# A change to a kernel

A Trainium2 kernel in raw Bass. Each change is traced through the code before it is run; then its result is given, and at the end why.

## The inputs

From the reference program:

~~~python
kernel_name = 'mk_perceiver_d1_seqx_r4_8da7d9'
~~~

The reference program's inputs, by name, type and shape:

~~~text
x: float32 [2, 256, 512]
ctx_512: float32 [2, 4096, 128]
L0_xattn_Wq: float32 [2048, 512]
L0_xattn_w_kc_q: float32 [16, 128, 384]
L0_xattn_w_kc_kv: float32 [16, 128, 128]
L0_xattn_W_qr: float32 [16, 384, 64]
L0_xattn_W_kr: float32 [16, 128, 64]
L0_xattn_Wo: float32 [512, 2048]
L0_attn_Wq: float32 [512, 512]
L0_attn_Wk: float32 [512, 512]
L0_attn_Wv: float32 [512, 512]
L0_attn_Wo: float32 [512, 512]
L0_ffn_wq_gate: int32 [1408, 512]
L0_ffn_s_gate: float32 [1408]
L0_ffn_wq_up: int32 [1408, 512]
L0_ffn_s_up: float32 [1408]
L0_ffn_wq_down: int32 [512, 1408]
L0_ffn_s_down: float32 [512]
~~~

## The kernel

This version passes the check below. Parts that the changes do not touch are left out, as marked.

~~~python
from contextlib import ExitStack
import numpy as np
import concourse.bass as bass
from concourse import mybir
F32 = mybir.dt.float32
F32R = mybir.dt.float32r
F16 = mybir.dt.float16
I32 = mybir.dt.int32
ALU = mybir.AluOpType
ACT = mybir.ActivationFunctionType
AX_X = mybir.AxisListType.X
P = 128
B, S, D = 2, 256, 512
NT = B * S // P
DC = D // P
H = 16
L = 4096
DCQ, R = 384, 64
QC = DCQ // P
CHUNK = 1024
NCH = L // CHUNK
HALF = 512
# ... lines 23 to 29 stand in the diff
HG = 4
EPS = 1e-5
ZERO_POINT = 128.0
PSCALE = 2.0 ** 14
EXP_BITS = 0x7F800000
EXP_ONE = 1 << 23
SPARE = 8
def build(nc, x, ctx_kv, wq_t, w_kcq, w_qr_t, w_kr_t, w_kckv, wo_t, cos_q, sin_q, cos_k, sin_k,
          w_mix, w_gu, w_dn, s_gu, s_dn, out):
    with ExitStack() as stack:
        def sem(name):
            return stack.enter_context(nc.semaphore(name))
        def sb(st, name, shape, dt=F32):
            return st.enter_context(nc.sbuf_tensor(name, shape, dt))
        ps_s = stack.enter_context(nc.psum_tensor("ps_s", [P, 4, HALF], F32))
        ps_t = stack.enter_context(nc.psum_tensor("ps_t", [P, 2, HALF], F32))
        ps_o = stack.enter_context(nc.psum_tensor("ps_o", [P, 2, HALF], F32))
        ident = sb(stack, "ident", [P, P])
        xres = sb(stack, "xres", [P, NT, D])
        arena = sb(stack, "arena", [P, 2 * H * B * S])
        qctx = arena[:, 0:H * B * S]
        wo_abs = arena[:, H * B * S:2 * H * B * S]
        kvr = sb(stack, "kvr", [P, B, L])
        stats = sb(stack, "stats", [P, NT, 6])
# ... lines 54 to 102 stand in the diff
            ynT = sb(st, "ynT", [P, 2, DC, P])
            fnT = sb(st, "fnT", [P, DC, TPH, P])
            qkv = sb(st, "qkv", [P, 2, 3, D])
# ... lines 106 to 108 left out
            wdn = sb(st, "wdn", [P, HC, D])
            gact = sb(st, "gact", [P, 2, S])
            hT = sb(st, "hT", [P, HC, S])
            sgu = sb(st, "sgu", [P, HC, 2])
# ... lines 113 to 123 stand in the diff
        const_ok = sem("const_ok")
        st_ln = sem("st_ln")
# ... lines 126 to 133 left out
        d_done = sem("d_done")
        c_done = sem("c_done")
        qhk_ok = sem("qhk_ok")
        g_ok = sem("g_ok")
        d_ok = sem("d_ok")
        qabs_ok = sem("qabs_ok")
        rope_mul = sem("rope_mul")
        qrope_ok = sem("qrope_ok")
        kmax_ok = sem("kmax_ok")
        kmax_all = sem("kmax_all")
        kexp_ok = sem("kexp_ok")
        krope = sem("krope")
        ktt_done = sem("ktt_done")
        kth_done = sem("kth_done")
        kt_done = sem("kt_done")
        knh_done = sem("knh_done")
        kn_done = sem("kn_done")
        s_done = sem("s_done")
        m_done = sem("m_done")
        exp_done = sem("exp_done")
        t_done = sem("t_done")
        hi_done = sem("hi_done")
        lo_done = sem("lo_done")
# ... lines 157 to 160 left out
        o_used = sem("o_used")
        ctx_half = sem("ctx_half")
        ctx_done = sem("ctx_done")
        qh_done = sem("qh_done")
        q_ready = sem("q_ready")
# ... lines 166 to 169 left out
        tr_ok = sem("tr_ok")
# ... lines 171 to 186 left out
        block = stack.enter_context(nc.Block())
        x_v = x.rearrange("b (u p) d -> p (b u) d", p=P)
# ... lines 189 to 195 stand in the diff
        def _(sp):
            def load_wq(h, i):
                sp.dma_start(wq_s[:, i, :, :].rearrange("p c k -> p (c k)"),
                             wq_t[bass.ds(h, 1), :, :].rearrange("h p n -> p (h n)")).then_inc(wq_in[i], 16)
            def load_wkcq(h, i):
                sp.dma_start(wkcq_s[:, i, :],
                             w_kcq[bass.ds(h, 1), :, :].rearrange("h p n -> p (h n)")).then_inc(wkcq_in[i], 16)
            def load_rest(h, i):
# ... lines 204 to 216 stand in the diff
                sp.wait_ge(b_done, h + 1)
# ... lines 218 to 224 stand in the diff
            sp.wait_ge(kt_done, 8 * B)
            sp.dma_start(wmix, w_mix).then_inc(wmix_in, 16)
            sp.wait_ge(ctx_done, SPARE + NQT)
            sp.wait_ge(pv_done, SPARE + 2 * NCHUNK)
            sp.dma_start(wdn[:, :, :].rearrange("p c n -> p (c n)").bitcast(I32), w_dn).then_inc(wdn_in, 16)
            sp.dma_start(sgu[:, :, :].rearrange("p c n -> p (c n)"), s_gu).then_inc(wdn_in, 16)
            sp.dma_start(sdn[:, :], s_dn.partition_broadcast(P)).then_inc(wdn_in, 16)
            sp.wait_ge(acc_done, 4)
# ... lines 233 to 241 left out
        def _(pool):
# ... lines 243 to 247 left out
            for s in (q_ready, ctx_done):
                pool.sem_inc(s, SPARE)
            def inverse_root(t0, n, done):
                pool.wait_ge(var_ok, done)
# ... lines 252 to 306 stand in the diff
                pool.wait_ge(s_done, SPARE + NCH * t - NCH)
                q = qctx[:, bass.ds(t * P, P)]
                nc.gpsimd.tensor_copy(q_hi[:, i, :], q).then_inc(qh_done, 1)
                pool.drain()
                nc.gpsimd.tensor_tensor(q_lo[:, i, :], q, q_hi[:, i, :].bitcast(F32),
                                        ALU.subtract).then_inc(q_ready, 1)
            def sum_chunks(t, i):
                pool.wait_ge(o_used, SPARE + t + 1)
                nc.gpsimd.tensor_tensor(osum[:, :, :], oscl[:, i, 0:2, :], oscl[:, i, 2:4, :],
                                        ALU.add).then_inc(ctx_half, 1)
                pool.drain()
# ... lines 318 to 350 stand in the diff
                    q = qkv[:, t % 2, 0, :].rearrange("p (h d) -> p h d", d=DK)[:, g * HG:(g + 1) * HG, :]
                    k = qkv[:, t % 2, 1, :].rearrange("p (k d) -> p k d", d=DK)
                    if t:
                        pool.wait_ge(mix_dve, MIX_STEPS * (t - 1) + MIX_FREE[g])
# ... lines 355 to 360 stand in the diff
                    s = mix[:, g * HG:(g + 1) * HG, :]
                    o = prod[:, 1 + n].rearrange("p h k d -> p h (k d)").rearrange("p h (d k) -> p h d k", k=H)
                    nc.gpsimd.tensor_tensor(o, s.unsqueeze(2).to_broadcast([P, HG, DK, H]),
                                            v.unsqueeze(1).to_broadcast([P, HG, DK, H]),
# ... lines 365 to 387 stand in the diff
            for c in range(DC):
                act.wait_ge(xnT_mm, c + 1)
                nc.scalar.copy(xnT[:, c, :], ps_s[:, c, :]).then_inc(xnT_ok, 1)
            def take_qhk(h, i):
                act.wait_ge(a_done, h + 1)
                nc.scalar.copy(qhk[:, i, :], ps_t[:, 0, :]).then_inc(qhk_ok, 1)
# ... lines 394 to 398 left out
            def take_qabs(h):
                act.wait_ge(c_done, h + 1)
                dst = qctx.rearrange("p (b c) -> p b c", b=B)[:, :, bass.ds(h * S, S)]
                nc.scalar.copy(dst, ps_o[:, 0, :].rearrange("p (b s) -> p b s", b=B)).then_inc(qabs_ok, 1)
# ... lines 403 to 405 left out
            with act.Fori(0, (H - 2) // 2) as pair:
                for h, i in ((2 * pair + 1, 1), (2 * pair + 2, 0)):
                    take_qhk(h + 1, 1 - i)
                    take_g_d(h, i)
# ... lines 410 to 422 stand in the diff
                nc.scalar.mul(pt_hi[:, j % 4, :], ps_t[:, j % 2, :], PSCALE).then_inc(hi_done, 1)
            def exponents(n, j):
                act.wait_ge(m_done, SPARE + n + 1)
                i, c = (j // NCH) % 2, j % NCH
                nc.scalar.activation(prob[:, j % 2, :],
                                     ps_s[:, 2 * (j % 2):2 * (j % 2) + 2, :].rearrange("p a c -> p (a c)"),
                                     ACT.Exp, bias=nmax[:, i, c:c + 1], scale=1.0,
                                     accum_out=rsum[:, i, c:c + 1]).then_inc(exp_done, 1)
            def weights_of_chunks(t, i):
                act.wait_ge(nrow_done, SPARE + t + 1)
                nc.scalar.activation(alpha[:, i, :], nmax[:, i, :], ACT.Exp, bias=nrow[:, i, :],
                                     scale=-1.0).then_inc(al_done, 1)
            def head(b, h, last):
                n0 = b * H * NSTEP + h * NSTEP
# ... lines 437 to 449 stand in the diff
            def take_t(n, dst):
                act.wait_ge(tr_done, n + 1)
                nc.scalar.copy(dst, ps_t[:, n % 2, :]).then_inc(tr_ok, 1)
# ... lines 453 to 478 left out
            def shift_gu(j):
                n = 2 * DC * P
                act.wait_ge(wgu_in[j], 16)
                w = wgu[:, j * n:(j + 1) * n]
                nc.scalar.activation(w, w.bitcast(I32), ACT.Copy, bias=-ZERO_POINT, scale=1.0).then_inc(wgu_ok, 1)
            def shift_down():
                act.wait_ge(wdn_in, 16 * 3)
                w = wdn[:, :, :].rearrange("p c n -> p (c n)")
                n = HC * D // 4
                for k in range(4):
                    v = w[:, k * n:(k + 1) * n]
                    nc.scalar.activation(v, v.bitcast(I32), ACT.Copy, bias=-ZERO_POINT, scale=1.0).then_inc(wdn_ok, 1)
            def silu_gate(p, j):
# ... lines 492 to 495 left out
                nc.scalar.activation(gact[:, n % 2, :], ps_s[:, n % 4, 0:S], ACT.Silu,
                                     scale=sgu[:, j, 0:1]).then_inc(gact_ok, 1)
            ctx_columns(0)
# ... lines 499 to 517 stand in the diff
                if j + 2 < HC:
                    shift_gu(j + 2)
# ... lines 520 to 527 left out
        def _(dve):
# ... lines 529 to 542 left out
            def q_rope(h, i):
                dve.wait_ge(b_done, h + 1)
                q = ps_s[:, 0:QC, :].rearrange("p c (b s) -> p c b s", b=B)
                o = qcos[:, i, :, :].rearrange("p c (b s) -> p c b s", b=B)
                nc.vector.tensor_tensor(o, q, cosq[:, :, :].unsqueeze(2).to_broadcast([P, QC, B, S]), ALU.mult)
                r = qrot[:, i, :, :].rearrange("p c (b s) -> p c b s", b=B)
                for dst, src, p0, p1 in ((0, 1, slice(0, P), slice(0, P)), (1, 0, slice(0, P), slice(0, P)),
                                         (2, 2, slice(0, P // 2), slice(P // 2, P)),
                                         (2, 2, slice(P // 2, P), slice(0, P // 2))):
                    sn = sinq[p1, dst, :]
# ... lines 553 to 576 stand in the diff
                                    ALU.mult).then_inc(kexp_ok, 1)
            dve.wait_ge(kexp_ok, 2)
            nc.vector.tensor_scalar(kexp[:, 2:3], kexp[:, 1:2], float(268 * EXP_ONE), None,
# ... lines 580 to 594 stand in the diff
                                               in1=pt_hi[:, j % 4, :], op0=ALU.mult,
                                               op1=ALU.subtract).then_inc(lo_done, 1)
            def chunk_maximum(n, j):
                dve.wait_ge(s_done, SPARE + n + 1)
                i, c = (j // NCH) % 2, j % NCH
                nc.vector.tensor_reduce(nmax[:, i, c:c + 1],
                                        ps_s[:, 2 * (j % 2):2 * (j % 2) + 2, :].rearrange("p a c -> p (a c)"),
                                        AX_X, ALU.max, negate=True).then_inc(m_done, 1)
# ... lines 603 to 605 left out
            def end_tile(t, i):
# ... lines 607 to 618 left out
                nc.vector.tensor_tensor(oscl[:, i, :, :], ps_o[:, i, :].rearrange("p (c d) -> p c d", c=NCH),
                                        weigh[:, i, :].unsqueeze(2).to_broadcast([P, NCH, P]),
                                        ALU.mult).then_inc(o_used, 1)
            def head(b, h, first, last):
                n0 = b * H * NSTEP + h * NSTEP
                t0 = b * H * TPH + h * TPH
                for j in range(NSTEP):
                    take_lo(2 * (n0 + j), 2 * j)
                    take_lo(2 * (n0 + j) + 1, 2 * j + 1)
                    if j == 0 and not first:
# ... lines 629 to 647 stand in the diff
                dve.wait_ge(acc_done, n + 1)
                nc.vector.tensor_tensor(xres[:, t, :], ps_o[:, n % 2, :], xres[:, t, :], ALU.add).then_inc(acc_used, 1)
                dve.wait_ge(acc_used, n + 1)
                nc.vector.bn_stats(stats[:, t, :], xres[:, t, :]).then_inc(st_ln, 1)
                dve.wait_ge(st_ln, 2 * NT + 2 * k + 1)
                nc.vector.bn_aggr(mv[:, t, :], stats[:, t, :]).then_inc(st_ln, 1)
                dve.wait_ge(st_ln, 2 * NT + 2 * k + 2)
                nc.vector.tensor_scalar(mv[:, t, 1:2], mv[:, t, 1:2], EPS, None, ALU.add).then_inc(var_ok, 1)
# ... lines 656 to 660 left out
            def mix_step(t, m):
# ... lines 662 to 667 left out
                if what == "mul":
# ... lines 669 to 674 left out
                    last = nc.vector.tensor_tensor(by_k, q.unsqueeze(2).to_broadcast([P, HG, H, DK]),
# ... lines 676 to 681 left out
                elif what == "mulv":
                    dve.wait_ge(mix_dve, done)
                    v = qkv[:, t % 2, 2, :].rearrange("p (k d) -> p d k", d=DK)
                    last = nc.vector.tensor_tensor(by_d, mix[:, heads, :].unsqueeze(2).to_broadcast([P, HG, DK, H]),
# ... lines 686 to 695 left out
            def gate_up(p, j):
                n = HC * p + j
                dve.wait_ge(gact_ok, n + 1)
                if p:
                    dve.wait_ge(acc_done, OUTS.index(("down", TPH - 1)) + 1)
                nc.vector.scalar_tensor_tensor(out=hT[:, j, :], in0=ps_s[:, n % 4, S:2 * S], scalar=sgu[:, j, 1:2],
                                               in1=gact[:, n % 2, :], op0=ALU.mult, op1=ALU.mult).then_inc(h_ok, 1)
            def finish(t):
                n = OUTS.index(("down", t))
                dve.wait_ge(acc_done, n + 1)
                if t:
                    dve.wait_ge(y_ok, t)
# ... lines 708 to 713 stand in the diff
                mix_step(0, m)
            layer_norm(2)
# ... lines 716 to 728 stand in the diff
            layer_norm(7)
            for j in range(HC):
                gate_up(1, j)
# ... lines 732 to 734 left out
        def _(pe):
# ... lines 736 to 773 left out
            def q_absorbed(h, i, first=False):
                pe.wait_ge(qrope_ok, h + 1)
                pe.wait_ge(g_ok, h + 1)
                if not first:
                    pe.wait_ge(qabs_ok, h)
                for c in range(QC):
                    last = nc.tensor.matmul(ps_o[:, 0, :], gmat[:, i, c, :], qcos[:, i, c, :],
                                            start=(c == 0), stop=(c == QC - 1))
                last.then_inc(c_done, 1)
# ... lines 783 to 798 left out
            fused_weights(H - 2, 0, H // 2)
            q_absorbed(H - 3, 1)
# ... lines 801 to 829 stand in the diff
                                                   ident[:, :])
                    last.then_inc(t_done, 1)
            def scores(j):
                i, c = (j // NCH) % 2, j % NCH
                for a in range(2):
                    o = ps_s[:, 2 * (j % 2) + a, :]
                    cols = slice(c * CHUNK + a * HALF, c * CHUNK + (a + 1) * HALF)
                    nc.tensor.matmul(o, q_hi[:, i, :], kt_hi[:, cols], start=True, stop=False)
                    nc.tensor.matmul(o, q_hi[:, i, :], kt_lo[:, cols], start=False, stop=False)
                    last = nc.tensor.matmul(o, q_lo[:, i, :], kt_hi[:, cols], start=False, stop=True)
                last.then_inc(s_done, 1)
            def weighed_keys(b, n, t, j):
                i, c = (j // NCH) % 2, j % NCH
                if c == 0:
                    pe.wait_ge(o_used, SPARE + t - 1)
                o = ps_o[:, i, c * P:(c + 1) * P]
                for u in range(2):
                    pe.wait_ge(lo_done, SPARE + 2 * n + u + 1)
                    for k in range(4):
# ... lines 849 to 856 stand in the diff
                    last.then_inc(pv_done, 1)
            def head(b, h, first, last):
# ... lines 859 to 879 stand in the diff
                head(b, H - 1, False, True)
            def turn(bank, src, ready, count):
# ... lines 882 to 885 left out
                for k in range(4):
                    last = nc.tensor.transpose(ps_t[:, n % 2, k * P:(k + 1) * P], src(k), ident[:, :])
                last.then_inc(tr_done, 1)
# ... lines 889 to 899 stand in the diff
                    last = nc.tensor.matmul(o, ctxT[:, h, :], wo_abs[:, h * D:(h + 1) * D],
# ... lines 901 to 925 left out
            def gate_up(p):
# ... lines 927 to 976 left out
             ("mulv", 0), ("sumv", 0), ("mulv", 2), ("sumv", 2), ("sumv", 1), ("sumv", 3)]
# ... lines 978 to 983 stand in the diff
            ("mix", 2), ("mix", 3), ("f", 2), ("f", 3)])
# ... lines 985 to 997 left out
def kernel(x, ctx_512, L0_xattn_Wq, L0_xattn_w_kc_q, L0_xattn_w_kc_kv, L0_xattn_W_qr, L0_xattn_W_kr,
# ... lines 999 to 1006 left out
    cos_q = cos.T[perm].reshape(QC, P, S).transpose(1, 0, 2).reshape(P, QC * S)
    sq = sin.T[perm].reshape(QC, P, S)
    sq = np.stack([sq[0], sq[1], np.concatenate([sq[2, P // 2:], sq[2, :P // 2]])])
    sin_q = sq.transpose(1, 0, 2).reshape(P, QC * S)
# ... lines 1011 to 1044 left out
~~~

## The check

Each version is built for the chip and then run in the instruction-level simulator with its race detector on. The run must end, and the outputs must be finite and agree with the reference within bounds. A version can fail by a data race, a semaphore race, a deadlock, NaN or inf, wrong values, a read of memory that it has not written, or a refusal by the build. The simulator fills memory that was never written with NaN and refuses most reads of bytes that still belong to an earlier tile.

## Change 1, to the kernel above

~~~diff
--- before.py
+++ after.py
@@ -23,7 +23,8 @@
 LB = L // P
 TPH = S // P
 NSTEP = NCH * TPH
-PIECE = 256
+PIECE = 512
+NP = L // PIECE
 HID = 1408
 HC = HID // P
 DK = D // H
@@ -54,49 +55,52 @@
         mv = sb(stack, "mv", [P, NT, 2])
         rstd = sb(stack, "rstd", [P, NT])
         mhalf = sb(stack, "mhalf", [P, NT])
-        kmax = sb(stack, "kmax", [P, H + 2])
+        kmax = sb(stack, "kmax", [P, NP + 2])
         kexp = sb(stack, "kexp", [P, 4], I32)
         kscale = kexp[:, 2:3].bitcast(F32)
         kunscale = kexp[:, 3:4].bitcast(F32)
-        with ExitStack() as st:
-            xn = sb(st, "xn", [P, NT, D])
-            xnT = sb(st, "xnT", [P, DC, B * S])
-            wq_s = sb(st, "wq_s", [P, 2, DC, P])
-            wkcq_s = sb(st, "wkcq_s", [P, 2, DCQ])
-            wqr_s = sb(st, "wqr_s", [R, 2, DCQ])
-            wkr_s = sb(st, "wkr_s", [R, 2, P])
-            wkckv_s = sb(st, "wkckv_s", [P, 2, P])
-            wot_s = sb(st, "wot_s", [P, 2, D])
-            cosq = sb(st, "cosq", [P, QC, S])
-            sinq = sb(st, "sinq", [P, QC, S])
-            cosk = sb(st, "cosk", [P, L])
-            sink = sb(st, "sink", [P, L])
-            krot = sb(st, "krot", [P, B, PIECE])
-            qhk = sb(st, "qhk", [P, 2, B * S])
-            gmat = sb(st, "gmat", [P, 2, QC, P])
-            qcos = sb(st, "qcos", [P, 2, QC, B * S])
-            qrot = sb(st, "qrot", [P, 2, QC, B * S])
-        with ExitStack() as st:
-            kn_hi = sb(st, "kn_hi", [P, B, L], F16)
-            kn_lo = sb(st, "kn_lo", [P, B, L], F16)
-            kn_raw = sb(st, "kn_raw", [P, CHUNK])
-            kt_hi = sb(st, "kt_hi", [P, L], F32R)
-            kt_lo = sb(st, "kt_lo", [P, L], F32R)
-            q_hi = sb(st, "q_hi", [P, 2, P], F32R)
-            q_lo = sb(st, "q_lo", [P, 2, P], F32R)
-            prob = sb(st, "prob", [P, 2, CHUNK])
-            pt_hi = sb(st, "pt_hi", [P, 4, HALF], F16)
-            pt_lo = sb(st, "pt_lo", [P, 4, HALF], F16)
-            nmax = sb(st, "nmax", [P, 2, NCH])
-            nrow = sb(st, "nrow", [P, 2, 1])
-            rsum = sb(st, "rsum", [P, 2, NCH])
-            alpha = sb(st, "alpha", [P, 2, NCH])
-            weigh = sb(st, "weigh", [P, 2, NCH])
-            junk = sb(st, "junk", [P, 2, NCH])
-            lsum = sb(st, "lsum", [P, 2, 1])
-            lrec = sb(st, "lrec", [P, 2, 1])
-            oscl = sb(st, "oscl", [P, 2, NCH, P])
-            osum = sb(st, "osum", [P, 2, P])
+        with ExitStack() as keys:
+            kn0_hi = sb(keys, "kn0_hi", [P, L], F16)
+            kn0_lo = sb(keys, "kn0_lo", [P, L], F16)
+            kn_raw = sb(keys, "kn_raw", [P, PIECE])
+            with ExitStack() as st:
+                cs_k = sb(st, "cs_k", [P, 2, 2, PIECE])
+                krot = sb(st, "krot", [P, B, PIECE])
+                xnT = sb(st, "xnT", [P, DC, B * S])
+                wq_s = sb(st, "wq_s", [P, 2, DC, P])
+                wkcq_s = sb(st, "wkcq_s", [P, 2, DCQ])
+                wqr_s = sb(st, "wqr_s", [R, 2, DCQ])
+                wkr_s = sb(st, "wkr_s", [R, 2, P])
+                wkckv_s = sb(st, "wkckv_s", [P, 2, P])
+                wot_s = sb(st, "wot_s", [P, 2, D])
+                cosq = sb(st, "cosq", [P, QC, S])
+                sinq = sb(st, "sinq", [P, QC, S])
+                qhk = sb(st, "qhk", [P, 2, B * S])
+                gmat = sb(st, "gmat", [P, 2, QC, P])
+                qcos = sb(st, "qcos", [P, 2, QC, B * S])
+                qrot = sb(st, "qrot", [P, 2, QC, B * S])
+                xn = qrot[:, :, :, :].rearrange("p i c s -> p (i c s)")[:, 0:NT * D]\
+                    .rearrange("p (t d) -> p t d", d=D)
+            with ExitStack() as st:
+                kt_hi = sb(st, "kt_hi", [P, L], F32R)
+                kt_lo = sb(st, "kt_lo", [P, L], F32R)
+                q_hi = sb(st, "q_hi", [P, 2, P], F32R)
+                q_lo = sb(st, "q_lo", [P, 2, P], F32R)
+                prob = sb(st, "prob", [P, 2, CHUNK])
+                pt_hi = sb(st, "pt_hi", [P, 4, HALF], F16)
+                pt_lo = sb(st, "pt_lo", [P, 4, HALF], F16)
+                nmax = sb(st, "nmax", [P, 2, NCH])
+                nrow = sb(st, "nrow", [P, 2, 1])
+                rsum = sb(st, "rsum", [P, 2, NCH])
+                alpha = sb(st, "alpha", [P, 2, NCH])
+                weigh = sb(st, "weigh", [P, 2, NCH])
+                junk = sb(st, "junk", [P, 2, NCH])
+                lsum = sb(st, "lsum", [P, 2, 1])
+                lrec = sb(st, "lrec", [P, 2, 1])
+                oscl = sb(st, "oscl", [P, 2, NCH, P])
+                osum = sb(st, "osum", [P, 2, P])
+                kn1_hi = sb(st, "kn1_hi", [P, L], F16)
+                kn1_lo = sb(st, "kn1_lo", [P, L], F16)
         with ExitStack() as st:
             ctxT = sb(st, "ctxT", [P, H, P])
             yn = sb(st, "yn", [P, 2, D])
@@ -113,11 +117,13 @@
             sdn = sb(st, "sdn", [P, D])
             dsc = sb(st, "dsc", [P, D])
             mixT = ctxT
+        kn_hi, kn_lo = (kn0_hi, kn1_hi), (kn0_lo, kn1_lo)
         wmix = kvr[:, :, :].rearrange("p b c -> p (b c)")
         wgu = arena[:, 0:HC * 2 * DC * P]
         x_in = sem("x_in")
         tab_in = sem("tab_in")
-        kv_in = sem("kv_in")
+        kv_in = [sem(f"kv_in{i}") for i in range(4)]
+        cs_in = [sem(f"cs_in{i}") for i in range(2)]
         wq_in = [sem(f"wq_in{i}") for i in range(2)]
         wkcq_in = [sem(f"wkcq_in{i}") for i in range(2)]
         wrest_in = [sem(f"wrest_in{i}") for i in range(2)]
@@ -189,7 +195,7 @@
         out_v = out.rearrange("b (u p) d -> p (b u) d", p=P)
         kv_v = ctx_kv.rearrange("b (p c) d -> p b (c d)", c=LB)
         NQT = B * H * TPH
-        KN_DONE = NCH + L // PIECE - 1
+        KN_DONE = B * NP
         NCHUNK = NQT * NCH
         T0 = 4 * H
         @block.sync
@@ -204,13 +210,20 @@
                 for dst, src in ((wqr_s, w_qr_t), (wkr_s, w_kr_t), (wkckv_s, w_kckv), (wot_s, wo_t)):
                     sp.dma_start(dst[:, i, :],
                                  src[bass.ds(h, 1), :, :].rearrange("h p n -> p (h n)")).then_inc(wrest_in[i], 16)
+            def load_turn(p, i):
+                for m, src in ((0, cos_k), (1, sin_k)):
+                    sp.dma_start(cs_k[:, i, m, :], src[:, bass.ds(p * PIECE, PIECE)]).then_inc(cs_in[i], 16)
             sp.dma_start(xres[:, :, :], x_v).then_inc(x_in, 16)
             load_wq(0, 0)
             load_wkcq(0, 0)
+            sp.dma_start(cosq[:, :, :].rearrange("p c s -> p (c s)"), cos_q).then_inc(tab_in, 16)
+            sp.dma_start(sinq[:, :, :].rearrange("p c s -> p (c s)"), sin_q).then_inc(tab_in, 16)
             load_rest(0, 0)
+            load_turn(0, 0)
             load_wq(1, 1)
             load_wkcq(1, 1)
             load_rest(1, 1)
+            load_turn(1, 1)
             def refill(h, i):
                 sp.wait_ge(a_done, h + 1)
                 load_wq(h + 2, i)
@@ -218,7 +231,12 @@
                 load_wkcq(h + 2, i)
                 sp.wait_ge(d_done, h + 1)
                 load_rest(h + 2, i)
-            with sp.Fori(0, (H - 2) // 2) as pair:
+            with sp.Fori(0, (NP - 2) // 2) as pair:
+                for h, i in ((2 * pair, 0), (2 * pair + 1, 1)):
+                    refill(h, i)
+                    sp.wait_ge(krope, 4 * (h + 1))
+                    load_turn(h + 2, i)
+            with sp.Fori((NP - 2) // 2, (H - 2) // 2) as pair:
                 refill(2 * pair, 0)
                 refill(2 * pair + 1, 1)
             sp.wait_ge(kn_done, KN_DONE)
@@ -252,55 +270,38 @@
                 nc.gpsimd.tensor_tensor(rstd[:, t0:t0 + n], mv[:, t0:t0 + n, 1], mhalf[:, 0:n],
                                         ALU.pow).then_inc(rstd_ok, 1)
             inverse_root(0, NT, 1)
-            def q_sum(h, i):
-                pool.wait_ge(rope_mul, h + 1)
-                nc.gpsimd.tensor_tensor(qcos[:, i, :, :], qcos[:, i, :, :], qrot[:, i, :, :],
-                                        ALU.add).then_inc(qrope_ok, 1)
-            def kv_rope(h):
-                at = h * PIECE
-                kv = kvr[:, :, bass.ds(at, PIECE)]
+            def kv_rope(p, i, k):
+                pool.wait_ge(cs_in[i], 32 * k)
+                kv = kvr[:, :, bass.ds(p * PIECE, PIECE)]
                 halves = kv.rearrange("p b (k a d) -> p b k a d", a=2, d=P // 2)
                 rot = krot[:, :, :].rearrange("p b (k a d) -> p b k a d", a=2, d=P // 2)
-                sn = sink[:, bass.ds(at, PIECE)].rearrange("p (k a d) -> p k a d", a=2, d=P // 2)
+                sn = cs_k[:, i, 1, :].rearrange("p (k a d) -> p k a d", a=2, d=P // 2)
                 for a in range(2):
                     nc.gpsimd.tensor_tensor(rot[:, :, :, a, :], halves[:, :, :, 1 - a, :],
                                             sn[:, :, a, :].unsqueeze(1).to_broadcast([P, B, PIECE // P, P // 2]),
                                             ALU.mult).then_inc(krope, 1)
                 pool.drain()
-                nc.gpsimd.tensor_tensor(kv, kv, cosk[:, bass.ds(at, PIECE)].unsqueeze(1).to_broadcast([P, B, PIECE]),
+                nc.gpsimd.tensor_tensor(kv, kv, cs_k[:, i, 0, :].unsqueeze(1).to_broadcast([P, B, PIECE]),
                                         ALU.mult).then_inc(krope, 1)
                 pool.drain()
                 nc.gpsimd.tensor_tensor(kv, kv, krot[:, :, :], ALU.add).then_inc(krope, 1)
-            q_sum(0, 0)
-            pool.wait_ge(kv_in, 16 * 3)
-            kv_rope(0)
-            with pool.Fori(0, (H - 2) // 2) as pair:
-                for h, i in ((2 * pair + 1, 1), (2 * pair + 2, 0)):
-                    q_sum(h, i)
-                    pool.wait_ge(krope, 4 * h)
-                    kv_rope(h)
-            q_sum(H - 1, 1)
-            pool.wait_ge(krope, 4 * (H - 1))
-            kv_rope(H - 1)
-            pool.wait_ge(kmax_ok, H + 1)
-            nc.gpsimd.partition_all_reduce(kmax[:, H + 1:H + 2], kmax[:, H:H + 1], P,
+                pool.drain()
+            with pool.Fori(0, NP // 2) as pair:
+                for q in range(4):
+                    pool.wait_ge(kv_in[q], 16)
+                kv_rope(2 * pair, 0, pair + 1)
+                kv_rope(2 * pair + 1, 1, pair + 1)
+            pool.wait_ge(kmax_ok, NP + 1)
+            nc.gpsimd.partition_all_reduce(kmax[:, NP + 1:NP + 2], kmax[:, NP:NP + 1], P,
                                            bass.bass_isa.ReduceOp.max).then_inc(kmax_all, 1)
-            pool.wait_ge(krope, 4 * H)
-            pool.wait_ge(c_done, H)
-            pool.wait_ge(qabs_ok, H)
-            pool.wait_ge(d_ok, H)
-            def split_keys(b, c0, n):
-                cols = bass.ds(c0, n)
-                if isinstance(c0, int):
-                    nc.gpsimd.tensor_scalar(kn_raw[:, 0:n], kvr[:, b, cols], kscale, None,
-                                            ALU.mult).then_inc(knh_done, 1)
-                else:
-                    nc.gpsimd.tensor_tensor(kn_raw[:, 0:n], kvr[:, b, cols], kscale.to_broadcast([P, n]),
-                                            ALU.mult).then_inc(knh_done, 1)
+            def split_keys(b, p):
+                cols = bass.ds(p * PIECE, PIECE)
+                nc.gpsimd.tensor_tensor(kn_raw[:, :], kvr[:, b, cols], kscale.to_broadcast([P, PIECE]),
+                                        ALU.mult).then_inc(knh_done, 1)
                 pool.drain()
-                nc.gpsimd.tensor_copy(kn_hi[:, b, cols], kn_raw[:, 0:n]).then_inc(knh_done, 1)
+                nc.gpsimd.tensor_copy(kn_hi[b][:, cols], kn_raw[:, :]).then_inc(knh_done, 1)
                 pool.drain()
-                nc.gpsimd.tensor_tensor(kn_lo[:, b, cols], kn_raw[:, 0:n], kn_hi[:, b, cols],
+                nc.gpsimd.tensor_tensor(kn_lo[b][:, cols], kn_raw[:, :], kn_hi[b][:, cols],
                                         ALU.subtract).then_inc(kn_done, 1)
                 pool.drain()
             def split_query(t, i):
@@ -318,33 +319,28 @@
                 nc.gpsimd.tensor_tensor(qctx[:, bass.ds(t * P, P)], osum[:, 0, :], osum[:, 1, :],
                                         ALU.add).then_inc(ctx_done, 1)
                 pool.wait_ge(ctx_done, SPARE + t + 1)
-            for b in range(B):
-                t0 = b * H * TPH
-                split_query(t0, 0)
-                if b == 0:
-                    pool.wait_ge(kexp_ok, 4)
-                    for c in range(NCH):
-                        split_keys(0, c * CHUNK, CHUNK)
-                split_query(t0 + 1, 1)
-                if b:
-                    sum_chunks(t0 - 1, 1)
-                split_query(t0 + 2, 0)
-                sum_chunks(t0, 0)
-                with pool.Fori(0, (H * TPH - 4) // 2) as pair:
-                    split_query(t0 + 2 * pair + 3, 1)
-                    sum_chunks(t0 + 2 * pair + 1, 1)
-                    split_query(t0 + 2 * pair + 4, 0)
-                    sum_chunks(t0 + 2 * pair + 2, 0)
-                    if b == 0:
-                        split_keys(1, pair * PIECE, PIECE)
-                t = t0 + H * TPH - 3
-                split_query(t + 2, 1)
-                sum_chunks(t, 1)
-                sum_chunks(t + 1, 0)
-                if b == 0:
-                    split_keys(1, L - 2 * PIECE, 2 * PIECE)
+            pool.wait_ge(kexp_ok, 4)
+            with pool.Fori(0, NP) as p:
+                split_keys(0, p)
+            pool.wait_ge(d_done, H)
+            split_query(0, 0)
+            split_query(1, 1)
+            pool.wait_ge(c_done, H)
+            pool.wait_ge(qabs_ok, H)
+            with pool.Fori(0, NP) as p:
+                split_query(2 * p + 2, 0)
+                sum_chunks(2 * p, 0)
+                split_query(2 * p + 3, 1)
+                sum_chunks(2 * p + 1, 1)
+                split_keys(1, p)
+            with pool.Fori(NP, NQT // 2 - 1) as pair:
+                split_query(2 * pair + 2, 0)
+                sum_chunks(2 * pair, 0)
+                split_query(2 * pair + 3, 1)
+                sum_chunks(2 * pair + 1, 1)
+            sum_chunks(NQT - 2, 0)
             sum_chunks(NQT - 1, 1)
-            def mix_products(t):
+            def mix_qk(t):
                 for n, g in enumerate((1, 3)):
                     if n == 0:
                         pool.wait_ge(qkv_ok, t + 1)
@@ -355,6 +351,7 @@
                     nc.gpsimd.tensor_tensor(prod[:, 1 + n], q.unsqueeze(2).to_broadcast([P, HG, H, DK]),
                                             k.unsqueeze(1).to_broadcast([P, HG, H, DK]),
                                             ALU.mult).then_inc(mix_pool, 1)
+            def mix_v(t):
                 for n, g in enumerate((1, 3)):
                     v = qkv[:, t % 2, 2, :].rearrange("p (k d) -> p d k", d=DK)
                     pool.wait_ge(mix_dve, MIX_STEPS * t + MIX_SUM[g])
@@ -365,23 +362,26 @@
                                             ALU.mult).then_inc(mix_pool, 1)
             inverse_root(0, 1, 2)
             inverse_root(1, 1, 3)
-            mix_products(0)
+            mix_qk(0)
+            mix_v(0)
             inverse_root(2, 1, 4)
-            mix_products(1)
+            mix_qk(1)
+            mix_v(1)
             inverse_root(3, 1, 5)
+            mix_qk(2)
             inverse_root(0, 1, 6)
             inverse_root(1, 1, 7)
-            mix_products(2)
-            mix_products(3)
+            mix_v(2)
+            mix_qk(3)
+            mix_v(3)
             inverse_root(2, 1, 8)
             inverse_root(3, 1, 9)
         @block.scalar
         def _(act):
-            act.dma_start(cosq[:, :, :].rearrange("p c s -> p (c s)"), cos_q).then_inc(tab_in, 16)
-            act.dma_start(sinq[:, :, :].rearrange("p c s -> p (c s)"), sin_q).then_inc(tab_in, 16)
-            act.dma_start(kvr[:, :, :], kv_v).then_inc(kv_in, 16)
-            act.dma_start(cosk[:, :], cos_k).then_inc(kv_in, 16)
-            act.dma_start(sink[:, :], sin_k).then_inc(kv_in, 16)
+            act.wait_ge(x_in, 16)
+            for q in range(4):
+                cols = slice(q * L // 4, (q + 1) * L // 4)
+                act.dma_start(kvr[:, :, cols], kv_v[:, :, cols]).then_inc(kv_in[q], 16)
             for s in (exp_done, hi_done, al_done):
                 act.sem_inc(s, SPARE)
             act.wait_ge(const_ok, 2)
@@ -410,13 +410,15 @@
                     take_qabs(h - 1)
             take_g_d(H - 1, 1)
             take_qabs(H - 2)
+            def key_columns(b, g):
+                act.wait_ge(ktt_done, 8 * b + g + 1)
+                nc.scalar.copy(kt_hi[:, g * HALF:(g + 1) * HALF], ps_t[:, g % 2, :]).then_inc(kth_done, 1)
+            act.wait_ge(krope, 4 * NP)
+            for g in range(4):
+                key_columns(0, g)
             take_qabs(H - 1)
-            act.wait_ge(qrope_ok, H)
-            act.wait_ge(krope, 4 * H)
-            def key_columns(b):
-                for g in range(8):
-                    act.wait_ge(ktt_done, 8 * b + g + 1)
-                    nc.scalar.copy(kt_hi[:, g * HALF:(g + 1) * HALF], ps_t[:, g % 2, :]).then_inc(kth_done, 1)
+            for g in range(4, 8):
+                key_columns(0, g)
             def take_hi(u, j):
                 act.wait_ge(t_done, SPARE + u + 1)
                 act.wait_ge(pv_done, SPARE + u - 3)
@@ -437,13 +439,15 @@
                 for j in range(NSTEP):
                     take_hi(2 * (n0 + j), 2 * j)
                     take_hi(2 * (n0 + j) + 1, 2 * j + 1)
-                    if not (last and j == NSTEP - 1):
+                    if not (last and b == B - 1 and j == NSTEP - 1):
                         exponents(n0 + j + 1, j + 1)
+                    if last and b < B - 1 and j in KEY_STEPS:
+                        key_columns(b + 1, 2 * (j - KEY_STEPS[0]))
+                        key_columns(b + 1, 2 * (j - KEY_STEPS[0]) + 1)
                     if j % NCH == NCH - 1:
                         weights_of_chunks(b * H * TPH + h * TPH + j // NCH, j // NCH)
+            exponents(0, 0)
             for b in range(B):
-                key_columns(b)
-                exponents(b * H * NSTEP, 0)
                 with act.Fori(0, H - 1) as h:
                     head(b, h, False)
                 head(b, H - 1, True)
@@ -499,19 +503,19 @@
             ctx_columns(1)
             take_xT(0)
             take_qkv(0)
+            shift_down()
             ctx_columns(2)
             take_xT(1)
             take_qkv(1)
             ctx_columns(3)
             take_xT(2)
             take_qkv(2)
-            shift_down()
             take_mixT(0)
+            shift_gu(0)
             take_mixT(1)
+            shift_gu(1)
             take_xT(3)
             take_qkv(3)
-            shift_gu(0)
-            shift_gu(1)
             take_fT(0)
             take_fT(1)
             for j in range(HC):
@@ -553,24 +557,27 @@
                     last = nc.vector.tensor_tensor(r[p0, dst, :, :], q[p1, src, :, :],
                                                    sn.unsqueeze(1).to_broadcast([sn.shape[0], B, S]), ALU.mult)
                 last.then_inc(rope_mul, 1)
-            def largest_key(h):
-                dve.wait_ge(krope, 4 * (h + 1))
-                nc.vector.tensor_reduce(kmax[:, bass.ds(h, 1)], kvr[:, :, bass.ds(h * PIECE, PIECE)],
+                dve.wait_ge(rope_mul, h + 1)
+                nc.vector.tensor_tensor(qcos[:, i, :, :], qcos[:, i, :, :], qrot[:, i, :, :],
+                                        ALU.add).then_inc(qrope_ok, 1)
+            def largest_key(p):
+                dve.wait_ge(krope, 4 * (p + 1))
+                nc.vector.tensor_reduce(kmax[:, bass.ds(p, 1)], kvr[:, :, bass.ds(p * PIECE, PIECE)],
                                         mybir.AxisListType.XY, ALU.max,
                                         apply_absolute_value=True).then_inc(kmax_ok, 1)
             dve.wait_ge(tab_in, 32)
             q_rope(0, 0)
-            with dve.Fori(0, (H - 2) // 2) as pair:
-                for h, i in ((2 * pair + 1, 1), (2 * pair + 2, 0)):
-                    q_rope(h, i)
-                    largest_key(h - 1)
-            q_rope(H - 1, 1)
-            largest_key(H - 2)
-            largest_key(H - 1)
-            dve.wait_ge(kmax_ok, H)
-            nc.vector.tensor_reduce(kmax[:, H:H + 1], kmax[:, 0:H], AX_X, ALU.max).then_inc(kmax_ok, 1)
+            with dve.Fori(0, NP // 2) as pair:
+                q_rope(2 * pair + 1, 1)
+                largest_key(2 * pair)
+                q_rope(2 * pair + 2, 0)
+                largest_key(2 * pair + 1)
+            dve.wait_ge(kmax_ok, NP)
+            nc.vector.tensor_reduce(kmax[:, NP:NP + 1], kmax[:, 0:NP], AX_X, ALU.max).then_inc(kmax_ok, 1)
+            q_rope(NP + 1, 1)
+            q_rope(NP + 2, 0)
             dve.wait_ge(kmax_all, 1)
-            nc.vector.tensor_scalar(kexp[:, 0:1], kmax[:, H + 1:H + 2].bitcast(I32), EXP_BITS, None,
+            nc.vector.tensor_scalar(kexp[:, 0:1], kmax[:, NP + 1:NP + 2].bitcast(I32), EXP_BITS, None,
                                     ALU.bitwise_and).then_inc(kexp_ok, 1)
             dve.wait_ge(kexp_ok, 1)
             nc.vector.tensor_scalar(kexp[:, 1:2], kexp[:, 0:1], float(15 * EXP_ONE), -1.0, ALU.max,
@@ -580,15 +587,15 @@
                                     ALU.add).then_inc(kexp_ok, 1)
             nc.vector.tensor_scalar(kexp[:, 3:4], kexp[:, 1:2], -1.0, -float(14 * EXP_ONE), ALU.mult,
                                     ALU.add).then_inc(kexp_ok, 1)
-            dve.wait_ge(kexp_ok, 4)
-            dve.wait_ge(qrope_ok, H)
-            dve.wait_ge(c_done, H)
-            def key_columns(b):
-                for g in range(8):
-                    dve.wait_ge(kth_done, 8 * b + g + 1)
-                    cols = slice(g * HALF, (g + 1) * HALF)
-                    nc.vector.tensor_tensor(kt_lo[:, cols], ps_t[:, g % 2, :], kt_hi[:, cols].bitcast(F32),
-                                            ALU.subtract).then_inc(kt_done, 1)
+            with dve.Fori(NP // 2 + 1, (H - 2) // 2) as pair:
+                q_rope(2 * pair + 1, 1)
+                q_rope(2 * pair + 2, 0)
+            q_rope(H - 1, 1)
+            def key_columns(b, g):
+                dve.wait_ge(kth_done, 8 * b + g + 1)
+                cols = slice(g * HALF, (g + 1) * HALF)
+                nc.vector.tensor_tensor(kt_lo[:, cols], ps_t[:, g % 2, :], kt_hi[:, cols].bitcast(F32),
+                                        ALU.subtract).then_inc(kt_done, 1)
             def take_lo(u, j):
                 dve.wait_ge(hi_done, SPARE + u + 1)
                 nc.vector.scalar_tensor_tensor(out=pt_lo[:, j % 4, :], in0=ps_t[:, j % 2, :], scalar=PSCALE,
@@ -629,19 +636,23 @@
                         end_tile(t0 - 1, 1)
                     if j == NCH:
                         end_tile(t0, 0)
-                    if not (last and j >= NSTEP - 2):
+                    if not (last and b == B - 1 and j >= NSTEP - 2):
                         chunk_maximum(n0 + j + 2, j + 2)
                     if j % NCH == 1:
                         row_maximum(t0 + j // NCH, j // NCH)
+                    if last and b < B - 1 and j in KEY_STEPS:
+                        key_columns(b + 1, 2 * (j - KEY_STEPS[0]))
+                        key_columns(b + 1, 2 * (j - KEY_STEPS[0]) + 1)
+            for g in range(8):
+                key_columns(0, g)
+            chunk_maximum(0, 0)
+            chunk_maximum(1, 1)
             for b in range(B):
-                key_columns(b)
-                chunk_maximum(b * H * NSTEP, 0)
-                chunk_maximum(b * H * NSTEP + 1, 1)
-                head(b, 0, True, False)
+                head(b, 0, b == 0, False)
                 with dve.Fori(1, H - 1) as h:
                     head(b, h, False, False)
                 head(b, H - 1, False, True)
-                end_tile((b + 1) * H * TPH - 1, 1)
+            end_tile(NQT - 1, 1)
             def layer_norm(k):
                 kind, t = NORMS[k]
                 n = OUTS.index(("out", t) if kind == "x" else ("mix", t))
@@ -708,6 +719,7 @@
                 nc.vector.tensor_tensor(dsc[:, :], ps_o[:, n % 2, :], sdn[:, :], ALU.mult).then_inc(acc_used, 1)
                 dve.wait_ge(acc_used, n + 1)
                 nc.vector.tensor_tensor(xres[:, t, :], dsc[:, :], xres[:, t, :], ALU.add).then_inc(y_ok, 1)
+            h_next = 0
             layer_norm(0)
             layer_norm(1)
             for m in range(MIX_STEPS):
@@ -716,13 +728,18 @@
             for m in range(MIX_STEPS):
                 mix_step(1, m)
             layer_norm(3)
+            for m in range(MIX_STEPS // 2):
+                mix_step(2, m)
             layer_norm(4)
             layer_norm(5)
             dve.wait_ge(wdn_in, 16 * 3)
-            for m in range(2 * MIX_STEPS):
+            for m in range(MIX_STEPS // 2, 2 * MIX_STEPS):
                 mix_step(2 + m // MIX_STEPS, m % MIX_STEPS)
-                if m % 2 and m // 2 < HC:
-                    gate_up(0, m // 2)
+                if m % 3 != 1 and h_next < HC:
+                    gate_up(0, h_next)
+                    h_next += 1
+            for j in range(h_next, HC):
+                gate_up(0, j)
             finish(0)
             finish(1)
             layer_norm(6)
@@ -801,29 +818,29 @@
             q_wide(H - 1, 1, H // 2)
             fused_weights(H - 1, 1, H // 2)
             q_absorbed(H - 2, 0)
-            q_absorbed(H - 1, 1)
-            pe.wait_ge(krope, 4 * H)
+            def key_columns(b, g):
+                for k in range(4):
+                    blk = 4 * g + k
+                    last = nc.tensor.transpose(ps_t[:, g % 2, k * P:(k + 1) * P],
+                                               kvr[:, b, blk * P:(blk + 1) * P], ident[:, :])
+                last.then_inc(ktt_done, 1)
+            pe.wait_ge(krope, 4 * NP)
             pe.wait_ge(qhk_ok, H)
             pe.wait_ge(g_ok, H)
-            pe.wait_ge(rope_mul, H)
-            pe.wait_ge(d_ok, H)
-            pe.wait_ge(qabs_ok, H)
-            def key_columns(b):
-                for g in range(8):
-                    if b and g < 2:
-                        pe.wait_ge(lo_done, SPARE + 2 * b * H * NSTEP)
-                    if g >= 2:
-                        pe.wait_ge(kt_done, 8 * b + g - 1)
-                    for k in range(4):
-                        blk = 4 * g + k
-                        last = nc.tensor.transpose(ps_t[:, g % 2, k * P:(k + 1) * P],
-                                                   kvr[:, b, blk * P:(blk + 1) * P], ident[:, :])
-                    last.then_inc(ktt_done, 1)
-                pe.wait_ge(kt_done, 8 * (b + 1))
-            def transposes(n, j):
+            for g in range(4):
+                if g >= 2:
+                    pe.wait_ge(kt_done, g - 1)
+                key_columns(0, g)
+            q_absorbed(H - 1, 1)
+            for g in range(4, 8):
+                pe.wait_ge(kt_done, g - 1)
+                key_columns(0, g)
+            def transposes(n, j, keys=None):
                 pe.wait_ge(exp_done, SPARE + n + 1)
                 for u in range(2):
                     pe.wait_ge(lo_done, SPARE + 2 * n + u - 1)
+                    if keys is not None:
+                        pe.wait_ge(kt_done, keys + u)
                     for k in range(4):
                         c0 = (4 * u + k) * P
                         last = nc.tensor.transpose(ps_t[:, u, k * P:(k + 1) * P], prob[:, j % 2, c0:c0 + P],
@@ -849,8 +866,8 @@
                         blk = c * (CHUNK // P) + 4 * u + k
                         hi = pt_hi[:, (2 * j + u) % 4, k * P:(k + 1) * P]
                         lo = pt_lo[:, (2 * j + u) % 4, k * P:(k + 1) * P]
-                        v_hi = kn_hi[:, b, blk * P:(blk + 1) * P]
-                        v_lo = kn_lo[:, b, blk * P:(blk + 1) * P]
+                        v_hi = kn_hi[b][:, blk * P:(blk + 1) * P]
+                        v_lo = kn_lo[b][:, blk * P:(blk + 1) * P]
                         nc.tensor.matmul(o, hi, v_hi, start=(u == 0 and k == 0), stop=False)
                         nc.tensor.matmul(o, hi, v_lo, start=False, stop=False)
                         last = nc.tensor.matmul(o, lo, v_hi, start=False, stop=(u == 1 and k == 3))
@@ -859,21 +876,34 @@
                 n0 = b * H * NSTEP + h * NSTEP
                 t0 = b * H * TPH + h * TPH
                 for j in range(NSTEP):
-                    transposes(n0 + j, j)
-                    if not (last and j >= NSTEP - 2):
+                    before = 2 * (j - KEY_STEPS[0])
+                    turned = last and b < B - 1 and before > 0
+                    transposes(n0 + j, j, 8 * (b + 1) + before - 1 if turned else None)
+                    if not (last and b == B - 1 and j >= NSTEP - 2):
                         if (j + 2) % NCH == 0:
                             pe.wait_ge(q_ready, SPARE + t0 + (j + 2) // NCH + 1)
+                        if last and b < B - 1 and j >= NSTEP - 2:
+                            pe.wait_ge(kt_done, 8 * (b + 1) + 2 * (j - NSTEP + 3))
+                        if first and j < 2:
+                            pe.wait_ge(kt_done, 8 * b + 2 * (j + 3))
                         scores(j + 2)
+                    if last and b < B - 1 and j in KEY_STEPS:
+                        for u in range(2):
+                            pe.wait_ge(lo_done, SPARE + 2 * (n0 + j) + u + 1)
+                            key_columns(b + 1, before + u)
                     if first and j < NCH:
-                        pe.wait_ge(kn_done, j + 1 if b == 0 else KN_DONE)
+                        pe.wait_ge(kn_done, 2 * (j + 1) if b == 0 else KN_DONE)
                     weighed_keys(b, n0 + j, t0 + j // NCH, j)
+            pe.wait_ge(rope_mul, H)
+            pe.wait_ge(kt_done, 2)
+            pe.wait_ge(q_ready, SPARE + 1)
+            scores(0)
+            pe.wait_ge(kt_done, 4)
+            scores(1)
+            pe.wait_ge(qabs_ok, H)
+            pe.wait_ge(d_ok, H)
+            pe.wait_ge(kt_done, 8)
             for b in range(B):
-                key_columns(b)
-                pe.wait_ge(q_ready, SPARE + b * H * TPH + 1)
-                if b:
-                    pe.wait_ge(exp_done, SPARE + b * H * NSTEP)
-                scores(0)
-                scores(1)
                 head(b, 0, True, False)
                 with pe.Fori(1, H - 1) as h:
                     head(b, h, False, False)
@@ -889,11 +919,13 @@
             def ready_out(n):
                 if n >= 2:
                     pe.wait_ge(acc_used, n - 1)
+                else:
+                    pe.wait_ge(o_used, SPARE + NQT - 1 + n)
                 return ps_o[:, n % 2, :]
             def context_out(t):
                 for g in range(4):
                     turn(("ctx", t, g), lambda k: qctx[:, ctx_tile(t, 4 * g + k):ctx_tile(t, 4 * g + k) + P],
-                         ctx_done, SPARE + NQT)
+                         ctx_done, SPARE + NQT // B * (t // TPH + 1))
                 pe.wait_ge(tr_ok, BANKS.index(("ctx", t, 3)) + 1)
                 o = ready_out(OUTS.index(("out", t)))
                 for h in range(H):
@@ -978,6 +1010,7 @@
 MIX_STEPS = len(MIX_ORDER)
 MIX_SUM = {g: MIX_ORDER.index(("sum", g)) + 1 for g in range(4)}
 MIX_FREE = {g: MIX_ORDER.index(("sumv", g)) + 1 for g in range(4)}
+KEY_STEPS = range(3, 7)
 BANKS = ([("ctx", 0, g) for g in range(4)] + [("ctx", 1, g) for g in range(4)] + [("x", 0)]
          + [("ctx", 2, g) for g in range(4)] + [("x", 1)] + [("ctx", 3, g) for g in range(4)]
          + [("x", 2), ("mix", 0), ("mix", 1), ("x", 3), ("f", 0), ("f", 1),
~~~

### Trace

1. Hunks in order.
- Constants: PIECE 256→512, NP = 8; kmax becomes [P, 10].
- Allocation: kn0_hi/kn0_lo/kn_raw in an outer scope; cs_k [P,2,2,512] replaces cosk/sink; xn becomes a view of qrot; kn1 stays in the attention scope.
- Semaphores: kv_in ×4, cs_in ×2; KN_DONE = 16.
- SP: tables, `load_turn`, two refill loops.
- Pool: kv_rope per piece, q_sum removed, new split order, mix_products divided.
- ACT: quartered kvr load, interleaved key_columns, shift_down/shift_gu moved.
- DVE: q sum added, loops re-cut, key_columns inside the last head of batch 0, mix(2) begun early, gate_up spread.
- PE: key_columns, scores and waits re-cut; ready_out and context_out waits; KEY_STEPS = 3..6.

2. Space. Persistent buffers: 512 + 8192 + 65536 + 32768 + about 216 = 107224 bytes. Keys add 18432, giving 125656. The projection scope adds 74752 (200408); the attention scope adds 72888 (198544). The Trainium skill gives about 208 KiB = 212992 usable, so both fit.

3. Overlays, as offsets after the keys. kt_hi 0–16384 lies over cs_k, krot and part of xnT. kt_lo 16384–32768 lies over xnT, wq, wkcq, wqr, wkr, wkckv. q_hi/q_lo lie on wot slot 0, prob on wot/cosq/sinq, pt_hi on qhk, pt_lo on gmat and qcos, kn1 on qcos/qrot. Does an early write meet a late reader?
- ACT writes kt_hi after `act.wait_ge(krope, 4 * NP)` = 32, the last kv_rope add, and after ktt_done, which PE raises behind all q_wide and fused_weights. The skill says matmuls complete in program order, so xnT and the weights are finished.
- q_hi follows `pool.wait_ge(d_done, H)`.
- pt_lo, nmax and prob follow t_done or s_done, both behind q_absorbed(15).
- kn1 follows `c_done, H`; q_absorbed(15) waited qrope_ok 16, the last qrot read.

No overlay is open.

4. xn as a qrot view: 2048 of 3072 floats. q_rope(0,0) writes qrot only after b_done 1, from PE work behind the xn transposes. Closed.

5. Rope pieces. `load_turn(h + 2, i)` follows krope ≥ 4(h+1), the completion of that piece. SP's first loop has 3 trips, loading pieces 2..7; 0 and 1 are preloaded. Pool waits cs_in[i] ≥ 32·k for k = 1..4, with one load outstanding per semaphore. Both DMAs of a load are required in full. The four kv_in are each waited at 16. Removed krope waits are replaced by `pool.drain()`. Could SP stall PE? Within Pool's rope loop krope depends only on kvr and cs_k, and load_turn(h+2) only on d_done(h+1), so no cycle appears.

6. DVE q_rope: 0; then 1..8 with largest_key 0..7; 9, 10; 11..14; 15. All 16 are covered. The added sum waits `rope_mul, h + 1` for its own products. Rewriting qcos slot i at h+2 needs b_done(h+3); the printed tail places q_absorbed(h) ahead of q_wide(h+2). kmax_ok reaches 8, then 9, which Pool awaits. Is kscale written before split_keys? Pool waits kexp_ok 4. kunscale reaches later DVE use through kn_done and pv_done.

7. Start of attention. PE key_columns g=0,1 use ps_t after qhk_ok and g_ok 16; g≥2 waits kt_done ≥ g−1. Where d lies in PSUM is on left-out lines. The d_ok wait now comes before head but after the key transposes; the old placing cannot settle it, and the printed waits fit a bank of ps_o. scores(0) waits rope_mul 16, kt_done 2 and q_ready SPARE+1; scores(1) kt_done 4; head kt_done 8. Tiles 0 and 1 are split after d_done 16 without qabs_ok: q_absorbed(13) had waited qabs_ok 13 and precedes that increment, so head 0 is written. Later tiles wait qabs_ok 16.

8. Batch crossover, h=15, b=0. Does new kt overwrite chunks still needed? At j=3, scores(5) is issued, then g=0,1 (chunk 0, whose last use was scores(4)). j=4: g=2,3 after scores(5). j=5: g=4,5 after scores(6). j=6: g=6,7 after scores(7). New scores(8) at j=6 wait kt_done 10, scores(9) at j=7 wait 12, and the next head waits 14 and 16. All match.

9. ps_t in the crossover. key_columns(g) waits lo_done for step j, half u. transposes at j=4 wait kt_done 9 and 10; at j=7, 15 and 16. Both banks are read before reuse.

10. A cycle? PE step j: transposes, scores, lo_done, keys, weighed_keys. ACT: take_hi, exponents(j+1), keys. DVE: take_lo, chunk_maximum(j+2), keys. Each wait points to an instruction already issued. At j=6 scores(8) needs q_ready SPARE+33: Pool's split_query(32) precedes sum_chunks(30) and needs only scores of tile 30 and end_tile(29). end_tile(31) now runs at b=1, j=0, because `first` is b == 0.

11. Pool tiles: 0,1; loop p=0..7 covers splits 2..17 and sums 0..15; the next loop pairs 8..30; then sums 62, 63. kn_done: 8 + 8 = 16; batch 0 chunk j waits 2(j+1), batch 1 waits 16.

12. Tail. context_out(0) may start at ctx_done SPARE+32, while Pool sums tiles 62/63. It reads only batch 0 columns. ps_o bank 0 waits o_used SPARE+63 (tile 62), bank 1 SPARE+64. ACT's early ctxT write overlays kn0_hi, whose PE reads precede tr_done. Other tail buffers need rstd from Pool after its sums; the wdn load keeps its full ctx_done wait.

13. Mix order. Pool: qk0,v0, root 4, qk1,v1, root 5, qk2, roots 6,7, v2,qk3,v3. DVE: ln3, half of mix 2, ln4, ln5, rest. The first MIX_ORDER entries are left out; the printed second half begins at ("mulv", 0), fitting 12 steps, so half of mix 2 needs only qk. For m = 6..23, twelve slots satisfy m % 3 != 1, enough for 11 gate_ups, in order. shift_gu after take_mixT(0) needs wgu, loaded after acc_done 4; BANKS puts all four contexts before mix 0. shift_down needs only DMA gated by finished attention.

14. Forecast: no fault is found. The riskiest access is overwriting kt_hi/kt_lo while batch 0 is still scored; PE order (scores before key_columns) and `pe.wait_ge(kt_done, 8 * (b + 1) + 2 * (j - NSTEP + 3))` close it. Residual doubt rests on left-out PSUM placement and the mix order.

Verdict before the run: it passes the check (chance of passing: 77 in 100).

### Result

The version passed the check.

## Why change 1 passed

A near version failed with a data race:

~~~text
PsumBankConflict: PSUM bank conflict (core 0): PE WRITE(ps_o) and the earlier DVE READ(ps_o) both use PSUM bank 7, partitions 0-31, and nothing orders them: the earlier instruction is DVE instruction #1290 and engine PE is only synchronized with DVE instructions through #1285.
Prior Instruction I-2302 : DVE TensorTensor wait:S[ctx_done]>=70 out=[dt.float32@oscl_set+512:[[1024, 128], [1, 512]]] in=[dt.float32@ps_o_set+512:[[1024, 128], [1, 512]], dt.float32@weigh_set+4:[[8, 128], [1, 4], [0, 128]]] op=AluOpType.mult  update:S[o_used]++1
[cut]
~~~

From that version to this one:

~~~diff
--- before.py
+++ after.py
@@ -920,4 +920,6 @@
                 if n >= 2:
                     pe.wait_ge(acc_used, n - 1)
+                else:
+                    pe.wait_ge(o_used, SPARE + NQT - 1 + n)
                 return ps_o[:, n % 2, :]
             def context_out(t):
~~~

The easiest place to break is the first write to `ps_o` bank 7 after attention. `context_out` now waits `SPARE + NQT // B * (t // TPH + 1)`, which is 8 + 32 = 40 for tiles 0 and 1. In the kernel before change 1 it waited `SPARE + NQT` = 72. That count was reached only after Pool had summed all 64 tiles, hence after every `o_used` increment. At 40, PE may start an output while DVE still scales the last tile, 63, out of `ps_o`.

The `else` branch in `ready_out` restores the order. For n = 0 it waits `o_used` ≥ 71, the end of tile 62 (bank 6). For n = 1 it waits ≥ 72, the end of tile 63 (bank 7).

The near version lacks those two lines. Its message names a PE write to bank 7 against DVE #1290. That instruction reads `ps_o_set+512`, updates `o_used`, and waits `ctx_done` ≥ 70 = 8 + 62, which marks it as `end_tile(NQT - 1, 1)`. PE was synchronized only through #1285. The PE write is likely the n = 1 output, since `OUTS` is left out.

The rule comes from the message, and the Trainium skill's PSUM page agrees: two engines on one bank and quadrant must be ordered.

On a chip. No chip run of this version is shown, and a pass in the simulator leaves that open.

The trace in hindsight. The forecast was right. Step 12 decided it: it saw that `context_out(0)` may start at `SPARE + 32` while Pool sums tiles 62 and 63, and closed it with 71 and 72 on `o_used`. Step 14 named the `kt_hi`/`kt_lo` overwrite as riskiest; the near run shows the `ps_o` wait was the tight one.

Step 5 is false in "load_turn(h+2) only on d_done(h+1)": `refill` also waits `a_done` and `b_done` at h + 1, and `krope` ≥ 4(h + 1) follows. No cycle arises from that.

Steps 7 (PSUM place of d), 13 (first half of `MIX_ORDER`, the `wgu` load) and 6 (use of `kunscale`) rested on left-out lines; the pass settles them for the simulator only.

To carry over. When a wait on a late count is lowered so that work starts earlier, list the other buffers that the old count also protected. Here the first write to `ps_o` bank 7 needed its own wait on that bank's last DVE read; bank 6's last read, in `end_tile(62, 0)` at `j == NCH`, stands before later `take_lo` calls whose `lo_done` PE had already awaited.
